# A change to a kernel

A Trainium2 kernel in Tile for eight cores. Each change is traced through the code before it is run; then its result is given, and at the end why.

## The inputs

From the reference program:

~~~python
kernel_name = 'mk_conv_seq_d1_conv_nchw512_3e84c6'
def setup_float32(seed: int = 0):
    np.random.seed(seed)
    _w = jnp.asarray
    def _rec_inputs():
        import jax
        import jax.numpy as jnp
        _gk = jax.random.key(0)
        x = -0.0001732 + 1 * jax.random.normal(jax.random.fold_in(_gk, 1), (4, 512, 48, 48), jnp.float32)
        return x
    x = _rec_inputs()
    def _L0_conv_setup():
        import math
        import jax, jax.numpy as jnp
        import numpy as np
        EPS = 1e-05
        NUM_GROUPS = 32
        def _group_norm(x, scale, bias):
            b, c, h, w = x.shape
            xr = x.reshape(b, NUM_GROUPS, c // NUM_GROUPS, h, w)
            mean = xr.mean(axis=(2, 3, 4), keepdims=True)
            var = xr.var(axis=(2, 3, 4), keepdims=True)
            xn = ((xr - mean) * jax.lax.rsqrt(var + EPS)).reshape(b, c, h, w)
            return xn * scale[None, :, None, None] + bias[None, :, None, None]
        key = jax.random.key(0)
        ks = jax.random.split(key, 4)
        B, C, H, W = (4, 512, 48, 48)
        return {'x': jax.random.normal(ks[0], (B, C, H, W), dtype=jnp.float32), 'gn_scale': jnp.ones((C,), dtype=jnp.float32), 'gn_bias': jnp.zeros((C,), dtype=jnp.float32), 'qkv_w': jax.random.normal(ks[1], (3 * C, C), dtype=jnp.float32) * (1.0 / math.sqrt(C)), 'qkv_b': jnp.zeros((3 * C,), dtype=jnp.float32), 'proj_w': jax.random.normal(ks[2], (C, C), dtype=jnp.float32) * (1.0 / math.sqrt(C)), 'proj_b': jnp.zeros((C,), dtype=jnp.float32), 'num_heads': 8}
    _L0_conv_all = _L0_conv_setup()
    _L0_conv_in = {k: v for k, v in _L0_conv_all.items() if k in ('gn_scale', 'gn_bias', 'qkv_w', 'qkv_b', 'proj_w', 'proj_b', )}
    del _L0_conv_all
    return {
        "x": x,
        "L0_conv_gn_scale": _L0_conv_in["gn_scale"],
        "L0_conv_gn_bias": _L0_conv_in["gn_bias"],
        "L0_conv_qkv_w": _L0_conv_in["qkv_w"],
        "L0_conv_qkv_b": _L0_conv_in["qkv_b"],
        "L0_conv_proj_w": _L0_conv_in["proj_w"],
        "L0_conv_proj_b": _L0_conv_in["proj_b"],
    }
def setup_inputs():
    return {k: jnp.asarray(v).astype(jnp.bfloat16) for k, v in setup_float32(0).items()}
~~~

## The kernel

This version passes the check below.

~~~python
import numpy as np
from concourse import mybir
import concourse.bass as bass
from concourse.libnrt import PhysicalAddress, get_dma_mask_from_physical, logical_to_physical_core_id
from concourse.masks import make_identity
BF = mybir.dt.bfloat16
F16 = mybir.dt.float16
F32 = mybir.dt.float32
I32 = mybir.dt.int32
ACT = mybir.ActivationFunctionType
ALU = mybir.AluOpType
ET = mybir.EngineType
AX = mybir.AxisListType
T = 1152
NT = T // 128
CHUNKS = [(0, 256), (256, 256), (512, 256), (768, 256), (1024, 128)]
VW = 65
KV = T + NT * 2 * VW
SCALE = float(np.float16(1.0 / np.sqrt(np.sqrt(64.0)))) ** 2
GROUP = [list(range(8))]
def input_shard_spec():
    return {"x": (("core_a", "core_b"), None, "hbm", None)}
def _phys(arm, rank):
    lg = arm.logical - arm.logical % 8 + rank
    return logical_to_physical_core_id(lg, arm.node_id_4 & 1, trn_type="TRN2")
def _route(arm, rank, engines=16):
    me, to = arm.pa.phys, _phys(arm, rank)
    free = get_dma_mask_from_physical(me, to)
    mine = [e for e in range(16) if free >> e & 1][:engines]
    pa = PhysicalAddress.from_phys(to)
    return dict(pid=pa.pnc, routing_id=pa.rid, dma_engine_mask=sum(1 << e for e in mine)), len(mine)
def kernel(tc, ins, outs):
    nc = tc.nc
    x_in = ins["x"][0].rearrange("(ct p) h w -> p ct (h w)", p=128)
    gsc, gbi = ins["L0_conv_gn_scale"], ins["L0_conv_gn_bias"]
    qkv_w, qkv_b = ins["L0_conv_qkv_w"], ins["L0_conv_qkv_b"]
    proj_w, proj_b = ins["L0_conv_proj_w"], ins["L0_conv_proj_b"]
    out = outs[0]
    import contextlib
    with contextlib.ExitStack() as es:
        P = lambda name, bufs: es.enter_context(tc.sbuf_pool(name=name, bufs=bufs))
        cst = P("cst", 1)
        wpool = P("wnat", 3)
        ppool = P("pexp", 13)
        npool = P("norm", 2)
        spool = P("small", 1)
        apool = P("aT", 3)
        S_ps = es.enter_context(tc.psum_pool(name="S", bufs=2))
        F_ps = es.enter_context(tc.psum_pool(name="F", bufs=1))
        A_ps = es.enter_context(tc.psum_pool(name="A", bufs=1))
        x_sb = cst.tile([128, 4, T], BF, name="x_sb")
        xn = cst.tile([128, 4, T], BF, name="xn")
        wT = [cst.tile([128, 4, 384], BF, name=f"wT{h}") for h in range(4)]
        pT = cst.tile([128, 4, 512], BF, name="pT")
        q_sb = [cst.tile([128, T], F16, name=f"q{h}") for h in range(4)]
        kv_own = [cst.tile([128, KV], F16, name=f"kvo{h}") for h in range(4)]
        kv_par = [cst.tile([128, KV], F16, name=f"kvp{h}") for h in range(4)]
        SENDS = [(4, w) for _, w in CHUNKS[:4]] + [(2, CHUNKS[4][1])] * 2
        y_sb = {}
        recv = [cst.tile([128, 7, n * w], BF, name=f"recv{g}") for g, (n, w) in enumerate(SENDS)]
        stat = cst.tile([128, 8], F32, name="stat")
        stat_par = cst.tile([128, 8], F32, name="stat_par")
        ident = cst.tile([128, 128], BF, name="ident")
        G = cst.tile([128, 128], F32, name="G")
        vecs = cst.tile([128, 32], F32, name="vecs")
        vb = cst.tile([128, 512], BF, name="vb")
        rows = cst.tile([20, 128], BF, name="rows")
        colf = cst.tile([128, 20], F32, name="colf")
        cc = es.enter_context(tc.collective(
            replica_groups=GROUP, sems=11,
            shared_outs=[stat_par[:]] + [t[:] for t in kv_par] + [t[:] for t in recv]))
        sems = cc.sems
        w_view = qkv_w.rearrange("(s h p) c -> p h s c", s=3, h=4, p=128)
        pw_view = proj_w.rearrange("(o p) c -> p o c", p=128)
        for ct in range(4):
            nc.sync.dma_start(out=x_sb[:, ct, :], in_=x_in[:, ct, :])
        wn = [None] * 4
        def load_w(h):
            wn[h] = wpool.tile([128, 3, 512], BF, name=f"wn{h}", tag="wn")
            if h > 1:
                nc.gpsimd.tensor_copy(wn[h][:, 0, 0:1], stat_par[:, 0:1])
            nc.sync.dma_start(out=wn[h][:], in_=w_view[:, h])
        load_w(0)
        nc.sync.dma_start(out=rows[0:4, :], in_=gsc.rearrange("(c p) -> c p", p=128))
        nc.sync.dma_start(out=rows[4:8, :], in_=gbi.rearrange("(c p) -> c p", p=128))
        nc.sync.dma_start(out=rows[8:16, :], in_=qkv_b[0:1024].rearrange("(c p) -> c p", p=128))
        nc.sync.dma_start(out=rows[16:20, :], in_=proj_b.rearrange("(c p) -> c p", p=128))
        nc.sync.dma_start(out=vb[:], in_=qkv_b[1024:1536].rearrange("(o c) -> o c", o=1).broadcast_to([128, 512]))
        load_w(1)
        pwn = wpool.tile([128, 4, 512], BF, name="pwn", tag="pwn", bufs=1)
        one = spool.tile([128, 1], F32, name="one")
        nc.vector.memset(one[:], 1.0)
        seen = spool.tile([128, 2, 1], F32, name="seen")
        warm = spool.tile([128, 1], F32, name="warm")
        nc.scalar.activation(out=warm[:], in_=one[:], func=ACT.Sqrt)
        make_identity(nc, ident[:])
        nc.gpsimd.memset(G[:], 1.0 / 32.0)
        Gv = G[:].rearrange("p (g c) -> p g c", c=16)
        nc.gpsimd.affine_select(out=Gv, in_=Gv, compare_op=ALU.is_ge, fill=0.0, base=0,
                                pattern=[[-16, 8], [0, 16]], channel_multiplier=1)
        nc.gpsimd.affine_select(out=Gv, in_=Gv, compare_op=ALU.is_ge, fill=0.0, base=15,
                                pattern=[[16, 8], [0, 16]], channel_multiplier=-1)
        for h in range(4):
            ones = kv_own[h][:, T:].rearrange("p (j d) -> p j d", d=VW)[:, :, 64:65]
            nc.gpsimd.memset(ones, 1.0)
        bn = spool.tile([128, 4, 3, 6], F32, name="bn")
        junk = spool.tile([128, T], BF, name="junk")
        acc = spool.tile([128, 2], F32, name="acc")
        sq = spool.tile([128, 4], F32, name="sq")
        st = stat[:].rearrange("p (c k) -> p c k", k=2)
        nc.scalar.activation(out=junk[:], in_=x_sb[:, 1, :], func=ACT.Identity, accum_out=acc[:, 0:1])
        nc.scalar.activation(out=junk[:], in_=x_sb[:, 1, :], func=ACT.Square, accum_out=acc[:, 1:2])
        for ct in (0, 2, 3):
            for c in range(3):
                nc.vector.bn_stats(out=bn[:, ct, c, :], in_=x_sb[:, ct, c * 384:(c + 1) * 384])
            nc.vector.bn_aggr(out=st[:, ct, :], in_=bn[:, ct])
            nc.vector.scalar_tensor_tensor(out=st[:, ct, 1:2], in0=st[:, ct, 0:1], scalar=st[:, ct, 0:1],
                                           in1=st[:, ct, 1:2], op0=ALU.mult, op1=ALU.add)
        nc.gpsimd.tensor_scalar(out=st[:, 1, :], in0=acc[:], scalar1=1.0 / T, scalar2=0.0, op0=ALU.mult, op1=ALU.add)
        def send_pair(dst, src, sem):
            for arm in tc.SwitchCoreId([ET.Pool], n=128):
                r, n = _route(arm, arm.logical % 8 ^ 1)
                assert n == 16
                cc.remote_dma(dst, src, remote_sem=sem, **r)
            cc.wait_inc(sem, 16, acquire=[dst])
        send_pair(stat_par[:], stat[:], sems[0])
        load_w(2)
        load_w(3)
        nc.gpsimd.tensor_copy(pwn[:, 0, 0:1], stat_par[:, 0:1])
        nc.sync.dma_start(out=pwn[:], in_=pw_view)
        def bank_pair(dt=F32, n=512):
            return [F_ps.tile([128, n], dt, name=f"F{b}", tag=f"F{b}")[:] for b in range(2)]
        def s_pair(dt=F32, n=512):
            t = S_ps.tile([128, 2, n], dt, name="S", tag="S")
            return [t[:, b, :] for b in range(2)]
        def normalize(ct, lo, n, eng):
            o, i_ = xn[:, ct, lo:lo + n], x_sb[:, ct, lo:lo + n]
            if eng is nc.scalar:
                nc.scalar.activation(out=o, in_=i_, func=ACT.Identity, scale=ga[:, ct:ct + 1], bias=gb[:, ct:ct + 1])
            else:
                eng.tensor_scalar(out=o, in0=i_, scalar1=ga[:, ct:ct + 1], scalar2=gb[:, ct:ct + 1],
                                  op0=ALU.mult, op1=ALU.add)
        with tc.manual_schedule(engines={ET.PE, ET.Activation}):
            TR = 66.0
            def w_fill(h, copies, pair=bank_pair):
                st = {}
                def tr(k):
                    if k == 0:
                        st["ps"] = pair(BF, 1024)
                    for ct in range(4):
                        o = k % 2 * 512 + ct * 128
                        nc.tensor.transpose(st["ps"][k // 2][:, o:o + 128], wn[h][:, k, ct * 128:(ct + 1) * 128], ident[:])
                    if k == 2:
                        for i, copy in enumerate(copies):
                            copy(wT[h][:, :, i * 128:(i + 1) * 128],
                                 st["ps"][i // 2][:, i % 2 * 512:i % 2 * 512 + 512].rearrange("p (c o) -> p c o", c=4))
                return [(4 * TR + 200, lambda k=k: tr(k)) for k in range(3)]
            def p_fill():
                st = {}
                def tr(ct):
                    if ct == 0:
                        st["ps"] = bank_pair(BF, 1024)
                    for o in range(4):
                        nc.tensor.transpose(st["ps"][ct // 2][:, (ct % 2 * 4 + o) * 128:(ct % 2 * 4 + o + 1) * 128],
                                            pwn[:, o, ct * 128:(ct + 1) * 128], ident[:])
                    if ct % 2:
                        nc.vector.tensor_copy(pT[:, ct - 1:ct + 1, :].rearrange("p c o -> p (c o)"), st["ps"][ct // 2])
                return [(4 * TR + 200, lambda ct=ct: tr(ct)) for ct in range(4)]
            def run(fill):
                for _, fn in fill:
                    fn()
            cps = s_pair(BF, 1024)[0]
            nc.tensor.transpose(cps[:, 0:20], rows[:], ident[0:20, 0:20])
            nc.scalar.copy(colf[:], cps[:, 0:20])
            gam, bet, bqk, pbf = colf[:, 0:4], colf[:, 4:8], colf[:, 8:16], colf[:, 16:20]
            late = []
            run(w_fill(0, [nc.scalar.copy] * 2 + [lambda *a: late.append(a)], s_pair))
            def warm_up(n):
                for _ in range(n):
                    nc.tensor.matmul(wps[0][:, 0:256], lhsT=ident[:], rhs=x_sb[:, 0, 0:256], start=True, stop=True)
            wps = bank_pair()
            warm_up(2)
            gps = A_ps.tile([128, 512], F32, name="av0")
            nc.tensor.matmul(gps[:, 0:8], lhsT=G[:], rhs=stat[:], start=True, stop=False)
            warm_up(1)
            nc.tensor.matmul(gps[:, 0:8], lhsT=G[:], rhs=stat_par[:], start=False, stop=True)
            warm_up(12)
            sm4 = lambda name: spool.tile([128, 4], F32, name=name)
            gm = gps[:, 0:8].rearrange("p (c k) -> p c k", k=2)
            msq, var, sd, rs, ga, mg, nb, gb = map(sm4, ["msq", "var", "sd", "rs", "ga", "mg", "nb", "gb"])
            nc.scalar.activation(out=msq[:], in_=gm[:, :, 0], func=ACT.Square)
            nc.vector.tensor_tensor(out=var[:], in0=gm[:, :, 1], in1=msq[:], op=ALU.subtract)
            nc.vector.tensor_scalar(out=var[:], in0=var[:], scalar1=0.0, scalar2=1e-5, op0=ALU.max, op1=ALU.add)
            nc.scalar.activation(out=sd[:], in_=var[:], func=ACT.Sqrt)
            nc.scalar.activation(out=warm[:], in_=sd[:, 0:1], func=ACT.Exp, scale=-1.0)
            nc.vector.tensor_tensor(out=mg[:], in0=gm[:, :, 0], in1=gam, op=ALU.mult)
            nc.vector.reciprocal(out=rs[:], in_=sd[:])
            nc.vector.tensor_tensor(out=ga[:], in0=rs[:], in1=gam, op=ALU.mult)
            nc.vector.tensor_tensor(out=nb[:], in0=rs[:], in1=mg[:], op=ALU.mult)
            nc.vector.tensor_tensor(out=gb[:], in0=bet, in1=nb[:], op=ALU.subtract)
            for ct in range(4):
                normalize(ct, 0, 256, nc.scalar if ct == 3 else nc.vector)
            for ct in range(4):
                normalize(ct, 512, 640, nc.gpsimd)
            for ct in range(2):
                normalize(ct, 256, 256, nc.vector)
            ROWS = [slice(0, 64), slice(64, 128)]
            paused = set()
            def order(ps):
                with tc.high_priority():
                    nc.vector.tensor_copy(seen[:, 0, :], ps[0][:, 0:1])
                    nc.vector.tensor_copy(seen[:, 1, :], ps[1][:, 0:1])
            def proj_fill(jobs, full=False, act="", pair=bank_pair):
                st = {}
                ops = []
                for flip in range(1 if full else 2):
                    for ct in range(4):
                        for i in range(max(map(len, jobs))):
                            ops.append((ct, flip, i))
                def mm(ct, flip, i):
                    for r in range(2):
                        b = r ^ flip
                        if i >= len(jobs[b]):
                            continue
                        rw, (kind, h, a, n) = slice(0, 128) if full else ROWS[r], jobs[b][i]
                        o = sum(j[3] for j in jobs[b][:i])
                        dst = st["ps"][b][:, o:o + n]
                        if kind == "v":
                            e0 = 256 + (a % 128)
                            lhsT, rhs = xn[rw, ct, a // 128 * 128:a // 128 * 128 + 128], wT[h][rw, ct, e0:e0 + n]
                        else:
                            s0 = 0 if kind == "q" else 128
                            lhsT, rhs = wT[h][rw, ct, s0:s0 + 128], xn[rw, ct, a:a + n]
                        nc.tensor.matmul(dst, lhsT=lhsT, rhs=rhs, start=(ct == 0 and flip == 0 and i == 0),
                                         stop=(ct == 3 and (full or flip == 1)), skip_group_check=True)
                def drain(eng):
                    for b in range(2):
                        o = i = 0
                        while i < len(jobs[b]):
                            kind, h, a, n = jobs[b][i]
                            if kind == "v":
                                m = 1
                                while n == 128 and i + m < len(jobs[b]) and jobs[b][i + m][0] == "v":
                                    m += 1
                                j0, e0, ne = a // 128, a % 128 // 64, n // 64
                                dst = kv_own[h][:, T:].rearrange("p (j e d) -> p j e d", e=2, d=VW)
                                bias = vb[:, h * 128 + a % 128:h * 128 + a % 128 + n]
                                bias = bias.rearrange("p (o e d) -> p o e d", o=1, d=64).broadcast_to([128, m, ne, 64])
                                nc.vector.tensor_tensor(
                                    out=dst[:, j0:j0 + m, e0:e0 + ne, 0:64],
                                    in0=st["ps"][b][:, o:o + m * n].rearrange("p (j e d) -> p j e d", j=m, d=64),
                                    in1=bias, op=ALU.add)
                            else:
                                m = 1
                                si = 0 if kind == "q" else 1
                                dst, src = (q_sb, kv_own)[si][h][:, a:a + n], st["ps"][b][:, o:o + n]
                                bias = bqk[:, si * 4 + h:si * 4 + h + 1]
                                if kind in eng:
                                    nc.scalar.activation(out=dst, in_=src, func=ACT.Identity, bias=bias)
                                else:
                                    nc.vector.tensor_scalar(out=dst, in0=src, scalar1=bias, scalar2=None, op0=ALU.add)
                            o += m * n
                            i += m
                def step(k):
                    if k == 0:
                        st["ps"] = pair()
                    mm(*ops[k])
                    if not full and 2 * (k + 1) == len(ops):
                        order(st["ps"])
                    if k + 1 == len(ops):
                        drain(act)
                def cost(op):
                    ns = [sum(e[3] for e in j) for j in jobs]
                    return 0.0 if op[2] else (sum(ns) if full else max(ns)) * 0.52
                fns = [(cost(ops[k]), lambda k=k: step(k)) for k in range(len(ops))]
                if not full:
                    paused.add(fns[len(ops) // 2 - 1][1])
                return fns
            q = lambda h, a, n: [("q", h, a, n)]
            k_ = lambda h, a, n: [("k", h, a, n)]
            v = lambda h, *js: [("v", h, j * 128, 128) for j in js]
            def send_kv(h):
                send_pair(kv_par[h][:], kv_own[h][:], sems[1 + h])
            units = [(0, c) for c in range(4)] + [(h, c) for h in range(1, 4) for c in range(3)]
            units += [(h, 3) for h in range(1, 4)] + [(h, 4) for h in range(4)]
            unit = {hc: u for u, hc in enumerate(units)}
            P_t, S_t, AV, aT, an_t = {}, {}, {}, {}, {}
            def steps_of(u):
                w = CHUNKS[units[u][1]][1]
                n = 512 // w
                return [(u, list(range(j, min(j + n, 18)))) for j in range(0, 18, n)]
            def kt(h, j):
                t = kv_own[h] if j < NT else kv_par[h]
                return t[:, j % NT * 128:(j % NT + 1) * 128]
            def vt(h, j):
                t = kv_own[h] if j < NT else kv_par[h]
                return t[:, T:].rearrange("p (j e d) -> p j e d", e=2, d=VW)[:, j % NT]
            def QK(st_):
                u, js = st_
                h, c = units[u]
                lo, w = CHUNKS[c]
                s_t = S_t[u, js[0]] = S_ps.tile([128, 2, 512], F32, name="S", tag="S")
                for i, j in enumerate(js):
                    k = kt(h, j)
                    for e, rw in enumerate(ROWS):
                        nc.tensor.matmul(s_t[:, e, i * w:(i + 1) * w], lhsT=k[rw], rhs=q_sb[h][rw, lo:lo + w],
                                         start=True, stop=True, skip_group_check=True)
            def EXP(st_):
                u, js = st_
                n = len(js) * CHUNKS[units[u][1]][1]
                p = P_t[u, js[0]] = ppool.tile([128, 2, 512], BF, name="P")
                nc.scalar.activation(out=p[:, :, 0:n], in_=S_t.pop((u, js[0]))[:, :, 0:n], func=ACT.Exp, scale=SCALE)
            def AVM(st_):
                u, js = st_
                h, c = units[u]
                w = CHUNKS[c][1]
                nt = w // 128
                if js[0] == 0:
                    AV[u] = [A_ps.tile([128, 512], F32, name=f"av{r}") for r in range(2)]
                p = P_t.pop((u, js[0]))
                for i, j in enumerate(js):
                    v = vt(h, j)
                    for e in range(2):
                        for t in range(nt):
                            n = e * nt + t
                            o = i * w + t * 128
                            for r, rw in enumerate(ROWS):
                                nc.tensor.matmul(AV[u][r][:, n * VW:(n + 1) * VW], lhsT=p[rw, e, o:o + 128],
                                                 rhs=v[rw, e, :], start=(j == 0 and n == 0), stop=(j == 17),
                                                 skip_group_check=True)
                if js[-1] == 17:
                    with tc.high_priority():
                        norm(u)
            def norm(u):
                nt = CHUNKS[units[u][1]][1] // 128
                n = 2 * nt
                a0, a1 = AV.pop(u)
                tmp = npool.tile([128, 4 * VW], F32, name="tmp")
                nc.vector.tensor_copy(tmp[:, 0:n * VW], a1[:, 0:n * VW])
                sm = npool.tile([128, 4, VW], F32, name="sm")
                nc.vector.tensor_tensor(out=sm[:, 0:n].rearrange("p n d -> p (n d)"), in0=a0[:, 0:n * VW],
                                        in1=tmp[:, 0:n * VW], op=ALU.add)
                rec = npool.tile([128, 4, 1], F32, name="rec")
                nc.vector.reciprocal(out=rec[:, 0:n], in_=sm[:, 0:n, 64:65])
                an = an_t[u] = npool.tile([128, 2, 2, 64], BF, name="an", bufs=4)
                nc.vector.tensor_tensor(out=an[:, 0:nt].rearrange("p t e d -> p e t d"),
                                        in0=sm[:, 0:n, 0:64].rearrange("p (e t) d -> p e t d", e=2),
                                        in1=rec[:, 0:n].rearrange("p (e t) o -> p e t o", e=2).broadcast_to([128, 2, nt, 64]),
                                        op=ALU.mult)
            def a_fill(hcs, s=False):
                def go():
                    ps = s_pair(BF, 1024)[0] if s else F_ps.tile([128, 1024], BF, name="F0", tag="F0")[:]
                    o = 0
                    for h, c in hcs:
                        w = CHUNKS[c][1]
                        if c not in aT:
                            aT[c] = apool.tile([128, 4, 256], BF, name=f"aT{c % 4}", bufs=1)
                        an = an_t.pop(unit[h, c])
                        for t in range(w // 128):
                            nc.tensor.transpose(ps[:, o + t * 128:o + (t + 1) * 128],
                                                an[:, t].rearrange("p e d -> p (e d)"), ident[:])
                        o += w
                    o = 0
                    for h, c in hcs:
                        w = CHUNKS[c][1]
                        nc.vector.tensor_copy(aT[c][:, h, 0:w], ps[:, o:o + w])
                        o += w
                return [(200 + TR * sum(CHUNKS[c][1] // 128 for _, c in hcs), go)]
            lst = {}
            def last_fill(hs):
                c = len(CHUNKS) - 1
                lo, w = CHUNKS[c]
                def go():
                    if 0 in hs:
                        lst["ps"] = bank_pair()
                        for oc in range(4):
                            nc.tensor.matmul(lst["ps"][oc % 2][:, oc // 2 * w:(oc // 2 + 1) * w], lhsT=ident[:],
                                             rhs=x_sb[:, oc, lo:lo + w], start=oc < 2, stop=False, skip_group_check=True)
                    for oc in range(4):
                        for h in hs:
                            nc.tensor.matmul(lst["ps"][oc % 2][:, oc // 2 * w:(oc // 2 + 1) * w],
                                             lhsT=pT[:, h, oc * 128:(oc + 1) * 128], rhs=aT[c][:, h, 0:w],
                                             start=False, stop=h == 3, skip_group_check=True)
                    if 3 in hs:
                        for g in (4, 5):
                            y_sb[g] = apool.tile([128, 2, w], BF, name=f"y{g}", bufs=1)
                        for oc in range(4):
                            o, i = y_sb[c + oc // 2][:, oc % 2, :], lst["ps"][oc % 2][:, oc // 2 * w:(oc // 2 + 1) * w]
                            if oc % 2:
                                nc.scalar.activation(out=o, in_=i, func=ACT.Identity, bias=pbf[:, oc:oc + 1])
                            else:
                                nc.vector.tensor_scalar(out=o, in0=i, scalar1=pbf[:, oc:oc + 1], scalar2=None, op0=ALU.add)
                return [(200 + (4 * len(hs) + (4 if 0 in hs else 0)) * TR, go)]
            def o_fill(c, ocs, full=False):
                lo, w = CHUNKS[c]
                st = {}
                if c not in y_sb:
                    y_sb[c] = apool.tile([128, 4, w], BF, name=f"y{c % 2}", bufs=1)
                ops = [(h, flip, i) for flip in range(1 if full else 2) for h in range(4) for i in range(len(ocs) // 2)]
                def step(k):
                    h, flip, i = ops[k]
                    if k == 0:
                        st["ps"] = bank_pair()
                    for r in range(2):
                        b, rw = r ^ flip, slice(0, 128) if full else ROWS[r]
                        oc = ocs[2 * i + b]
                        nc.tensor.matmul(st["ps"][b][:, i * w:(i + 1) * w], lhsT=pT[rw, h, oc * 128:(oc + 1) * 128],
                                         rhs=aT[c][rw, h, 0:w], start=(h == 0 and flip == 0 and i == 0),
                                         stop=(h == 3 and (full or flip == 1)), skip_group_check=True)
                    if not full and 2 * (k + 1) == len(ops):
                        order(st["ps"])
                    if k + 1 == len(ops):
                        for i in range(len(ocs)):
                            nc.vector.scalar_tensor_tensor(
                                out=y_sb[c][:, ocs[i], :], in0=st["ps"][i % 2][:, i // 2 * w:(i // 2 + 1) * w],
                                scalar=pbf[:, ocs[i]:ocs[i] + 1], in1=x_sb[:, ocs[i], lo:lo + w],
                                op0=ALU.add, op1=ALU.add)
                fns = [(w * 0.52, lambda k=k: step(k)) for k in range(len(ops))]
                paused.add(fns[len(ops) // 2 - 1][1])
                return fns
            def gather(g):
                c, ocs = (g, range(4)) if g < 4 else (4, range(2 * g - 8, 2 * g - 6))
                lo, w = CHUNKS[c]
                sem = sems[5 + g]
                for arm in tc.SwitchCoreId([ET.Pool, ET.SP], n=512):
                    rank = arm.logical % 8
                    if rank == 0:
                        total = 0
                        for r in range(1, 8):
                            total += bin(get_dma_mask_from_physical(_phys(arm, r), arm.pa.phys)).count("1")
                        cc.wait_inc(sem, total, acquire=[recv[g][:]])
                        for r in range(8):
                            o = out[r // 2].rearrange("(oc p) h w -> p oc (h w)", p=128)
                            o = o[:, ocs[0]:ocs[-1] + 1, r % 2 * T + lo: r % 2 * T + lo + w]
                            src = y_sb[g][:] if r == 0 else recv[g][:, r - 1, :].rearrange("p (oc w) -> p oc w", w=w)
                            nc.sync.dma_start(out=o, in_=src)
                    else:
                        rt, n = _route(arm, 0)
                        cc.remote_dma(recv[g][:, rank - 1, :], y_sb[g][:].rearrange("p o w -> p (o w)"),
                                      remote_sem=sem, **rt)
            OWN = 3
            allsteps = [steps_of(u) for u in range(len(units))]
            seq = [allsteps[u][i] for i in range(4) for u in range(OWN)]
            for u in range(OWN):
                seq += allsteps[u][4:]
            for u in range(OWN, len(units)):
                seq += allsteps[u]
            avseq = [s_ for u in range(len(units)) for s_ in allsteps[u]]
            pos = {(s_[0], s_[1][0]): i for i, s_ in enumerate(seq)}
            n = len(seq)
            last = {u: max(i for i, s_ in enumerate(seq) if s_[0] == u) for u in range(len(units))}
            end = {units[u]: last[u] for u in last}
            queue = []
            def at(step, pieces):
                queue.append((step, pieces))
            call = lambda fn, *a: [(0, lambda: fn(*a))]
            def a_pair():
                return [A_ps.tile([128, 512], F32, name=f"av{b}")[:] for b in range(2)]
            at(0, proj_fill([k_(0, 512, 256), k_(0, 768, 256)], True, pair=a_pair))
            at(0, proj_fill([v(0, 0, 1, 2, 3), v(0, 4, 5, 6, 7)], True))
            at(0, proj_fill([k_(0, 1024, 128), v(0, 8)], True, pair=a_pair))
            at(0, call(send_kv, 0))
            at(0, proj_fill([q(0, 768, 256), []], True))
            at(end[0, 3] + 4, a_fill([(0, c) for c in range(4)]))
            for h in range(1, 3):
                at(end[h, 2] + 4, a_fill([(h, c) for c in range(3)]))
            for h in range(1, 4):
                at(0, w_fill(h, [nc.vector.tensor_copy] * 3))
                at(0, proj_fill([q(h, 0, 512), k_(h, 0, 512)]))
                at(0, proj_fill([v(h, 0, 1, 2, 3), v(h, 4, 5, 6, 7)]))
                at(0, proj_fill([k_(h, 512, 512), q(h, 512, 256) + k_(h, 1024, 128) + v(h, 8)]))
                at(0, call(send_kv, h))
            at(0, p_fill())
            at(0, proj_fill([q(0, 1024, 128) + q(1, 768, 384), q(2, 768, 384)]))
            at(0, proj_fill([q(3, 768, 256), q(3, 1024, 128)], True))
            for c in range(3):
                t = end[3, c] + 4
                at(t, a_fill([(3, c)]))
                at(t, o_fill(c, [0, 1]))
                at(t, o_fill(c, [2, 3]))
                at(t, call(gather, c))
            at(end[2, 3] + 4, a_fill([(1, 3), (2, 3)]))
            t = end[3, 3] + 3
            at(t, a_fill([(3, 3)]))
            at(t, o_fill(3, [0, 1]))
            at(t, o_fill(3, [2, 3]))
            at(t, call(gather, 3))
            at(end[1, 4] + 4, a_fill([(0, 4), (1, 4)]))
            at(end[2, 4] + 3, a_fill([(2, 4)]))
            at(end[2, 4] + 3, last_fill(range(3)))
            state = {"ops": [], "t": 0, "credit": 0.0}
            def pump(g, budget):
                state["credit"] = min(state["credit"], 350.0) + budget
                while True:
                    if not state["ops"]:
                        nxt = next((e for e in queue if e[0] <= g), None)
                        if nxt is None or (sum(c for c, _ in nxt[1]) and g < state["t"]):
                            return
                        queue.remove(nxt)
                        state["ops"] = list(nxt[1])
                    cost, fn = state["ops"][0]
                    if cost and state["credit"] <= 0:
                        return
                    state["busy"] = state.get("busy", 0) + cost
                    fn()
                    state["credit"] -= cost
                    state["ops"].pop(0)
                    if fn in paused:
                        paused.discard(fn)
                        return
                    if not state["ops"]:
                        if state.pop("busy"):
                            state["t"] = g + (3 if g > 6 else 0)
            run(proj_fill([q(0, 0, 256), k_(0, 0, 256)], True, act="q"))
            nc.scalar.copy(*late[0])
            for ct in range(2, 4):
                normalize(ct, 256, 256, nc.vector)
            run(proj_fill([q(0, 256, 256), k_(0, 256, 256)], True, pair=s_pair))
            QK(seq[0])
            run(proj_fill([q(0, 512, 256), []], True))
            QK(seq[1])
            ai = hold = 0
            for g in range(n):
                EXP(seq[g])
                if g + 2 < n:
                    QK(seq[g + 2])
                budget = 1060.0 if g < 4 else 650.0
                for _ in range(2 if g > 4 else 0):
                    if ai < n and g >= hold and pos[avseq[ai][0], avseq[ai][1][0]] <= g - 1:
                        AVM(avseq[ai])
                        if avseq[ai][1][-1] == 17:
                            hold = g + 2
                        ai += 1
                        budget -= 264.0
                pump(g, budget)
            while ai < n:
                AVM(avseq[ai])
                ai += 1
            g = n + 10
            while queue or state["ops"]:
                pump(g, 10.0 ** 6)
                g += 10
            run(a_fill([(3, 4)], True))
            run(last_fill([3]))
            gather(4)
            gather(5)
~~~

## The check

Each version is built for the chip and then run in the instruction-level simulator with its race detector on. The run must end, and the outputs must be finite and agree with the reference within bounds. A version can fail by a data race, a semaphore race, a deadlock, NaN or inf, wrong values, a read of memory that it has not written, or a refusal by the build. The simulator fills memory that was never written with NaN and refuses most reads of bytes that still belong to an earlier tile. Tile gives a tile its slot at its first write; tiles of one tag take their slots in the order in which the code first writes them, while other ready work may be reordered; a deadlock over slots is found when the kernel is built.

## Change 1, to the kernel above

~~~diff
--- before.py
+++ after.py
@@ -66,6 +66,8 @@
         vb = cst.tile([128, 512], BF, name="vb")
         rows = cst.tile([20, 128], BF, name="rows")
         colf = cst.tile([128, 20], F32, name="colf")
+        recs = cst.tile([128, 5, 4, 4], F32, name="recs")
+        flags = [cst.tile([1, 1], I32, name=f"flag{i}") for i in range(3)]
         cc = es.enter_context(tc.collective(
             replica_groups=GROUP, sems=11,
             shared_outs=[stat_par[:]] + [t[:] for t in kv_par] + [t[:] for t in recv]))
@@ -88,6 +90,8 @@
         nc.sync.dma_start(out=vb[:], in_=qkv_b[1024:1536].rearrange("(o c) -> o c", o=1).broadcast_to([128, 512]))
         load_w(1)
         pwn = wpool.tile([128, 4, 512], BF, name="pwn", tag="pwn", bufs=1)
+        oneb = spool.tile([128, 1], BF, name="oneb")
+        nc.vector.memset(oneb[:], 1.0)
         one = spool.tile([128, 1], F32, name="one")
         nc.vector.memset(one[:], 1.0)
         seen = spool.tile([128, 2, 1], F32, name="seen")
@@ -340,7 +344,8 @@
                 sm = npool.tile([128, 4, VW], F32, name="sm")
                 nc.vector.tensor_tensor(out=sm[:, 0:n].rearrange("p n d -> p (n d)"), in0=a0[:, 0:n * VW],
                                         in1=tmp[:, 0:n * VW], op=ALU.add)
-                rec = npool.tile([128, 4, 1], F32, name="rec")
+                h, c = units[u]
+                rec = recs[:, c, h, :].rearrange("p (n o) -> p n o", o=1)
                 nc.vector.reciprocal(out=rec[:, 0:n], in_=sm[:, 0:n, 64:65])
                 an = an_t[u] = npool.tile([128, 2, 2, 64], BF, name="an", bufs=4)
                 nc.vector.tensor_tensor(out=an[:, 0:nt].rearrange("p t e d -> p e t d"),
@@ -366,6 +371,77 @@
                         nc.vector.tensor_copy(aT[c][:, h, 0:w], ps[:, o:o + w])
                         o += w
                 return [(200 + TR * sum(CHUNKS[c][1] // 128 for _, c in hcs), go)]
+            def flag_fill(i, cs):
+                def go():
+                    n = 2 * CHUNKS[cs[0]][1] // 128
+                    r = recs[:, cs[0]:cs[-1] + 1, :, 0:n]
+                    mm = npool.tile([128, 2], F32, name="mm")
+                    nc.vector.tensor_reduce(out=mm[:, 0:1], in_=r, op=ALU.max, axis=AX.XYZ)
+                    nc.vector.tensor_reduce(out=mm[:, 1:2], in_=r, op=ALU.min, axis=AX.XYZ)
+                    bad = npool.tile([128, 2], BF, name="bad")
+                    nc.vector.tensor_scalar(out=bad[:, 0:1], in0=mm[:, 0:1], scalar1=1e18, scalar2=None, op0=ALU.is_gt)
+                    nc.vector.scalar_tensor_tensor(out=bad[:, 1:2], in0=mm[:, 1:2], scalar=1e-30, in1=bad[:, 0:1],
+                                                   op0=ALU.is_lt, op1=ALU.add)
+                    ps = F_ps.tile([128, 512], F32, name="F0", tag="F0") if i < 2 else S_ps.tile(
+                        [128, 2, 512], F32, name="S", tag="S")[:, 0, :]
+                    nc.tensor.matmul(ps[0:1, 0:1], lhsT=bad[:, 1:2], rhs=oneb[:], start=True, stop=True)
+                    nc.vector.tensor_copy(flags[i][:], ps[0:1, 0:1])
+                return [(300, go)]
+            def slow_softmax(c):
+                lo, w = CHUNKS[c]
+                pieces = [(kv, a, min(512, T - a)) for kv in (kv_own, kv_par) for a in range(0, T, 512)]
+                for h in range(4):
+                    for t in range(w // 128):
+                        q0 = lo + t * 128
+                        an = npool.tile([128, 2, 64], BF, name="an_s")
+                        for e, rw in enumerate(ROWS):
+                            def scores(i):
+                                kv, a, n = pieces[i]
+                                ps = F_ps.tile([128, 512], F32, name=f"F{i % 2}", tag=f"F{i % 2}")
+                                nc.tensor.matmul(ps[:, 0:n], lhsT=q_sb[h][rw, q0:q0 + 128], rhs=kv[h][rw, a:a + n],
+                                                 start=True, stop=True)
+                                return ps[:, 0:n]
+                            top = npool.tile([128, 8], F32, name="top")
+                            for i in range(6):
+                                nc.vector.tensor_reduce(out=top[:, i:i + 1], in_=scores(i), op=ALU.max, axis=AX.X)
+                            nc.vector.tensor_reduce(out=top[:, 6:7], in_=top[:, 0:6], op=ALU.max, axis=AX.X)
+                            nc.vector.tensor_scalar(out=top[:, 7:8], in0=top[:, 6:7], scalar1=-SCALE, scalar2=None,
+                                                    op0=ALU.mult)
+                            pr = [ppool.tile([128, 2, 512], BF, name="P") for _ in range(3)]
+                            pt = [ppool.tile([128, 2, 512], BF, name="P") for _ in range(3)]
+                            row = lambda ts, j: ts[j // 8][:, j % 8 // 4, j % 4 * 128:j % 4 * 128 + 128]
+                            for i in range(6):
+                                sc = scores(i)
+                                kv, a, n = pieces[i]
+                                for j in range(n // 128):
+                                    g = (i // 3) * NT + a // 128 + j
+                                    nc.scalar.activation(out=row(pr, g), in_=sc[:, j * 128:j * 128 + 128], func=ACT.Exp,
+                                                         scale=SCALE, bias=top[:, 7:8])
+                            for b in range(3):
+                                m = min(8, 18 - 8 * b)
+                                ps = F_ps.tile([128, 1024], BF, name="F0", tag="F0")
+                                for j in range(m):
+                                    nc.tensor.transpose(ps[:, j * 128:j * 128 + 128], row(pr, 8 * b + j), ident[:])
+                                nc.vector.tensor_copy(pt[b][:].rearrange("p a n -> p (a n)")[:, 0:m * 128],
+                                                      ps[:, 0:m * 128])
+                            ps = F_ps.tile([128, 512], F32, name="F1", tag="F1")
+                            for j in range(18):
+                                nc.tensor.matmul(ps[:, 0:VW], lhsT=row(pt, j), rhs=vt(h, j)[:, e, :],
+                                                 start=j == 0, stop=j == 17)
+                            nc.vector.reciprocal(out=top[:, 0:1], in_=ps[:, 64:65])
+                            nc.vector.tensor_scalar(out=an[:, e, :], in0=ps[:, 0:64], scalar1=top[:, 0:1], scalar2=None,
+                                                    op0=ALU.mult)
+                        ps = F_ps.tile([128, 1024], BF, name="F0", tag="F0")
+                        nc.tensor.transpose(ps[:, 0:128], an[:].rearrange("p e d -> p (e d)"), ident[:])
+                        nc.vector.tensor_copy(aT[c][:, h, t * 128:t * 128 + 128], ps[:, 0:128])
+            def guard(i, cs):
+                bad = nc.values_load(flags[i][:], engines=[ET.PE, ET.Activation, ET.DVE],
+                                     skip_runtime_bounds_check_because="only compared with zero")
+                with tc.If(bad != 0):
+                    for c in cs:
+                        slow_softmax(c)
+                    if cs[-1] == 4:
+                        run(last_fill(range(4)))
             lst = {}
             def last_fill(hs):
                 c = len(CHUNKS) - 1
@@ -382,7 +458,7 @@
                                              lhsT=pT[:, h, oc * 128:(oc + 1) * 128], rhs=aT[c][:, h, 0:w],
                                              start=False, stop=h == 3, skip_group_check=True)
                     if 3 in hs:
-                        for g in (4, 5):
+                        for g in (4, 5) if 4 not in y_sb else ():
                             y_sb[g] = apool.tile([128, 2, w], BF, name=f"y{g}", bufs=1)
                         for oc in range(4):
                             o, i = y_sb[c + oc // 2][:, oc % 2, :], lst["ps"][oc % 2][:, oc // 2 * w:(oc // 2 + 1) * w]
@@ -474,17 +550,22 @@
             at(0, proj_fill([q(0, 1024, 128) + q(1, 768, 384), q(2, 768, 384)]))
             at(0, proj_fill([q(3, 768, 256), q(3, 1024, 128)], True))
             for c in range(3):
-                t = end[3, c] + 4
-                at(t, a_fill([(3, c)]))
-                at(t, o_fill(c, [0, 1]))
-                at(t, o_fill(c, [2, 3]))
-                at(t, call(gather, c))
+                at(end[3, c] + 4, a_fill([(3, c)]))
+            t = end[3, 2] + 4
+            at(t, flag_fill(0, [0, 1, 2]))
+            at(t + 3, call(guard, 0, [0, 1, 2]))
+            for c in range(3):
+                at(t + 3, o_fill(c, [0, 1]))
+                at(t + 3, o_fill(c, [2, 3]))
+                at(t + 3, call(gather, c))
             at(end[2, 3] + 4, a_fill([(1, 3), (2, 3)]))
             t = end[3, 3] + 3
             at(t, a_fill([(3, 3)]))
-            at(t, o_fill(3, [0, 1]))
-            at(t, o_fill(3, [2, 3]))
-            at(t, call(gather, 3))
+            at(t, flag_fill(1, [3]))
+            at(t + 3, call(guard, 1, [3]))
+            at(t + 3, o_fill(3, [0, 1]))
+            at(t + 3, o_fill(3, [2, 3]))
+            at(t + 3, call(gather, 3))
             at(end[1, 4] + 4, a_fill([(0, 4), (1, 4)]))
             at(end[2, 4] + 3, a_fill([(2, 4)]))
             at(end[2, 4] + 3, last_fill(range(3)))
@@ -542,5 +623,7 @@
                 g += 10
             run(a_fill([(3, 4)], True))
             run(last_fill([3]))
+            run(flag_fill(2, [4]))
+            guard(2, [4])
             gather(4)
             gather(5)
~~~

### Trace

**Step 1. The hunks.**
- Constants: `recs` [128,5,4,4] F32 and three `flags` [1,1] I32, in `cst` (bufs 1).
- `oneb`, a BF column memset to 1.0 in `spool`.
- `norm`: the `rec` tile of `npool` goes; `rec` becomes a view of `recs[:, c, h, :]`.
- New functions: `flag_fill` (tags `mm`, `bad`; PSUM F0 or S), `slow_softmax` (tags `an_s`, `top`, P, F0, F1), `guard` (`values_load`, `tc.If`).
- `last_fill`: y4 and y5 are created only if absent.
- Queue: `o_fill` and `gather` of chunks 0 to 2 move behind guard 0; those of chunk 3 move behind guard 1.
- Tail: flag 2 and guard 2 come before `gather(4)`.

**Step 2. SBUF space, bytes per partition, rounded to 32.**
- `cst`: x_sb and xn 18432, wT 12288, pT 4096, q 9216, eight KV tiles of 4672 = 37376, recv 57344 + 7168, small tiles 2336. Sum 148256.
- `wpool` 13312; `ppool` 13 × 2048 = 26624; old `npool` 6336; `spool` about 3008; `apool` 8192 + 4096 + 1024 = 13312. Sum about 210848.
- Added: recs 320, flags 96, oneb 32, mm 64, bad 64, an_s 512, top 64, less rec 64. Growth 1088.

The total is near 211936. The Trainium skill's SBUF page leaves about 208 KiB = 212992 after the DMA scratch. It fits by about 1 KiB. PSUM gains no tag: S has 4 banks, F 2, A 2.

**Step 3. Are all bytes of `recs` that are read written first?** `norm` writes `rec[:, 0:n]`, with n = 4 for chunks 0 to 3 and n = 2 for chunk 4. `flag_fill` reads `recs[:, cs[0]:cs[-1] + 1, :, 0:n]` with n = `2 * CHUNKS[cs[0]][1] // 128`: 4, 4 and 2. For flag 0, the list puts `a_fill([(3, 2)])` ahead of it, and that pops `an_t`, so norm of (3,2) is already in the code. Flag 1 follows `a_fill([(3, 3)])`, and flag 2 follows `a_fill([(3, 4)], True)`. The columns 2:4 of chunk 4 stay unread.

**Step 4. Operands of the flag.** Each reduce takes F32 of up to three free dimensions into F32. `bad` is BF holding 0, 1 or 2; column 0 is written before the second instruction reads it as `in1`. The matmul has [128,1] by [128,1], both BF, into `ps[0:1, 0:1]` with start set. A Vector copy turns F32 into I32. The sums hold 2304 exponentials of ordinary size, so reciprocals lie far below 1e18 and far above 1e-30. The flag is 0, and the slow path is skipped at run time.

**Step 5. Can a guard run ahead of its flag?** `pump` takes the first entry with `e[0] <= g`. Flag 0 has step t, guard 0 has t + 3 and stands later in the list. If `state["t"]` holds the flag back, `pump` returns without looking further. Flag 0 therefore always precedes guard 0, and flag 1 precedes guard 1.

**Step 6. Slots inside the If.** A guard is reached only with `state["ops"]` empty, so no earlier fill is half done on F0 or F1. The exception would be `lst["ps"]`, held from `last_fill(range(3))` to `last_fill([3])`. That entry stands after guard 1 in the list, and guard 2 follows `last_fill([3])`. P needs 3 + 3 tiles per e. The main loop keeps few tiles outstanding: nine steps per unit, two AVMs per step, two steps of hold, so it has caught up by then. Six of 13 are available, and each e frees its six inside the block. `an_s` and `top` have two slots of their own.

**Step 7. Does moving the o_fills starve `an`, which has four slots?** Six o_fills of 8 × 133 = 1065 now have queue step end[3,2] + 7. The mean budget is 650 less one AVM of 264, so about 386 per step: with up to 350 of saved credit, roughly two or three steps plus two idle ones for each. Six take about 24 steps, and the loop has 27 + 20 = 47 left after end[3,2]. So `a_fill([(1, 3), (2, 3)])` is emitted at about +35, only some three steps before norm(1,4). Live `an` tiles are then (1,3), (2,3), (3,3), (0,4); should norm(1,4) come first after all, (1,4) must await a slot.

Is there a cycle? The blocked instruction would be the Vector write of `an` (1,4). AV banks free earlier, at the copy into `tmp` and the add into `sm`. `sm` has two slots: (1,4) and (2,4) take them, and `sm` (3,4) waits, holding the `av0` bank of (3,4). No AV tile is allocated after that unit. PE goes on through the o_fills to the transposes of (1,3) and (2,3), which need neither `sm` nor the late `an` tiles. They release the slots, and (3,3) frees a third. All three transposes precede guard 1, so the If does not stand in front of its own release. This would cost delay and leaves no cycle.

**Step 8. Shared tags of `apool`.** `aT0` serves chunks 0 and 4. Chunk 0's last readers, `o_fill(0, …)`, precede `a_fill([(0, 4), (1, 4)])` in the list, and so does guard 0's conditional write. `y0` serves chunks 0 and 2: `gather(0)` is called before `o_fill(2, …)`, so its read can release the slot. `y1` for chunk 3 follows `gather(1)` likewise.

**Step 9. The slow path as built code.** Pieces are 512, 512, 128 per side; tile numbers run 0 to 8 and 9 to 17, so all 18 rows of `pr` are written. The transposes take BF into BF PSUM of 1024 columns, one bank. Score matmuls take fp16 with both operands on the same 64 rows. Outputs of 512 fp32 meet the one-bank limit. `top[:, 7:8]` is an F32 bias. In guard 2, `last_fill(range(4))` has both 0 and 3 in `hs`, allocates a new pair, and finds `4 in y_sb`, so it rewrites the y4 and y5 that the gathers read later.

**Step 10. Order around the If.** PE, Activation and Vector load the flag. The matmul for it precedes the load on PE, and the Vector chain depends only on norms whose AVMs were emitted earlier. The writes of `aT` and y inside are tracked as tile accesses on those three engines; the gathers on Pool and SP come after. `kv_par` was already acquired in `send_pair`. How `values_load` and `tc.If` are lowered inside the manual schedule is not on the printed lines.

**Step 11. Weighing.** No fault was found. The riskiest new access is the late `an` (1,4) slot, which the a_fill transposes ahead of guard 1 close, since they wait on nothing blocked. Remaining doubt lies in the narrow SBUF margin and in the If inside the manual schedule. The forecast is a pass.

Verdict before the run: it passes the check (chance of passing: 72 in 100).

### Result

The version deadlocked.

~~~text
concourse.bass_interp.DeadlockException: Deadlock detected!
Tile P_4606 (needed by I-4583, BassTileConditionalBlock from kernel.py::440) is waiting for a slot of tag 'P' (without tag= or offset=, a tile's tag is its name) of pool 'pexp' (bufs=13); only 1 of that tag's slots is held (by P_4546), but this control-flow block can't start until as many are free as its body uses.
If the tiles on a line above must be live at the same time, raise bufs= for their tag or give some of them another tag.
Core 0, ins I-9577, InstActivation from kernel.py::316 deadlocked waiting for instruction I-4583, BassTileConditionalBlock from kernel.py::440 to start in instruction I-9577
Core 0, ins I-9577, InstActivation from kernel.py::316 deadlocked waiting for instruction I-9551, InstTensorCopy from kernel.py::425 to start in instruction I-9577
Core 0, ins I-9579, InstMatmult from kernel.py::310 deadlocked waiting for instruction I-4583, BassTileConditionalBlock from kernel.py::440 to start in instruction I-9579
Core 0, ins I-9580, InstMatmult from kernel.py::310 deadlocked waiting for instruction I-9579, InstMatmult from kernel.py::310 to start in instruction I-9580
Core 0, ins I-9581, InstMatmult from kernel.py::310 deadlocked waiting for instruction I-9580, InstMatmult from kernel.py::310 to start in instruction I-9581
Core 0, ins I-9583, InstMatmult from kernel.py::332 deadlocked waiting for instruction I-9582
~~~

## Trying a fix

Step 6 took six free P slots to be enough. By the message, block I-4583 starts only when as many slots of 'P' are free as its body uses, and one of 13 is held, by P_4546. Guard 0's body asks for 3 * 4 * 2 * 2 * 6 = 288 P tiles, so it likely claims all 13. `EXP(seq[g])` precedes `pump`, while an AVM needs a position of at most g - 1, so step g's P is always live at guards 0 and 1. P_4546 is likely that tile; its AVM follows the block on PE. The message is cut at I-9582. The added `pr` and `pt` lines set this off. One cure is to give the slow path storage outside that tag, and SBUF has about 1 KiB spare. `xn` is dead after the projections, and its 4608 columns are exactly 2 * 18 * 128.

~~~diff
--- before.py
+++ after.py
@@ -408,7 +408,6 @@
                             nc.vector.tensor_scalar(out=top[:, 7:8], in0=top[:, 6:7], scalar1=-SCALE, scalar2=None,
                                                     op0=ALU.mult)
-                            pr = [ppool.tile([128, 2, 512], BF, name="P") for _ in range(3)]
-                            pt = [ppool.tile([128, 2, 512], BF, name="P") for _ in range(3)]
-                            row = lambda ts, j: ts[j // 8][:, j % 8 // 4, j % 4 * 128:j % 4 * 128 + 128]
+                            pr, pt = [xn[:, 2 * z:2 * z + 2, :].rearrange("p c t -> p (c t)") for z in range(2)]
+                            row = lambda ts, j: ts[:, j * 128:j * 128 + 128]
                             for i in range(6):
                                 sc = scores(i)
@@ -423,6 +422,5 @@
                                 for j in range(m):
                                     nc.tensor.transpose(ps[:, j * 128:j * 128 + 128], row(pr, 8 * b + j), ident[:])
-                                nc.vector.tensor_copy(pt[b][:].rearrange("p a n -> p (a n)")[:, 0:m * 128],
-                                                      ps[:, 0:m * 128])
+                                nc.vector.tensor_copy(pt[:, b * 1024:b * 1024 + m * 128], ps[:, 0:m * 128])
                             ps = F_ps.tile([128, 512], F32, name="F1", tag="F1")
                             for j in range(18):
~~~

No block asks for a P slot any more, and F0, F1, `an_s` and `top` have no holder whose last use follows a guard. All projections stand before guard 0 in the list, so the writes of `xn` only follow old reads, and SBUF does not grow. Reuse for each e orders Activation and Vector behind earlier PE reads, without a cycle. The remaining risk is a fault hidden so far: the late `an` slots around guard 1, or the lowering of the If. Chance of passing: 77 in 100.

The patched version passed the check.

The run confirms that the guards build and the outputs agree, though not on a chip. With flags of 0 it does not test the slow path's values. The patch cures the fault but gives up overlap: the next `e` writes `xn` only after this one's reads. "always live at guards 0 and 1" is shown for guard 0 only. If guard 1 leaves the queue after `while ai < n`, no P is live.

## Why change 1 failed

The deciding rule comes from the message: a control-flow block starts only when the slots of a tag that its body claims for tiles it first-writes are all free at once, however few tiles one round needs. Under `tc.manual_schedule`, a tile whose last read is written behind the block, on a listed engine that the block occupies, cannot give its slot back before the block starts. One slot of 13 was held, so 12 free slots were too few and the block claimed all 13. Step g's P is always held inside the main loop, so at guard 0 the one holder is that tile. `tc.manual_schedule` fixes that order on PE. Before the change, only `EXP` wrote P tiles and no block claimed their tag.

On a chip. The build stops while the instructions are being ordered, so no program exists and nothing reaches a chip.

The trace in hindsight. Step 6 went wrong: "Six of 13 are available, and each e frees its six inside the block." It assumed that slots rotate within the block one round at a time, and that being "caught up" is enough. The question was whether any P tile is live when a guard is emitted, and the order of the main loop answers it.

Step 6's "nine steps per unit" also holds only for the 256-wide chunks; the 128-wide one has five.

Step 7 asked the right question, whether the If stands "in front of its own release", but only for `an`. Step 11 then named that slot as the riskiest. The patched version leaves the `an` slots as they were and passes, so they were not the fault.

To carry over. When an If block first-writes tiles of a tag that the surrounding pipeline also uses, count the slots its whole body claims. Check that as many slots are free beside the tiles of that tag that are live at the block and whose release is written after it on an engine that the block occupies and `tc.manual_schedule` lists. If the body claims every slot and `tc.manual_schedule` fixes that engine's order, no such tile that is used only outside the block may be live.
